# A change to a kernel

A Trainium2 kernel in raw Bass. Each change is traced through the code before it is run; then its result is given, and at the end why.

## The inputs

From the reference program:

~~~python
kernel_name = 'mk_lm_tower_d2_tok_ids768_r4_9cca65'
~~~

The reference program's inputs, by name, type and shape:

~~~text
x: int32 [4, 1024]
L0_tok_embed_matrix: float32 [50257, 192]
L0_attn_W_in: float32 [192, 384]
L0_attn_conv_w: float32 [192, 1, 3]
L0_attn_conv_b: float32 [192]
L0_attn_B: float32 [192, 8]
L0_attn_C: float32 [192, 8]
L0_attn_D: float32 [192]
L0_attn_W_out: float32 [192, 192]
L0_ffn_g1: float32 [192]
L0_ffn_b1: float32 [192]
L0_ffn_g2: float32 [192]
L0_ffn_b2: float32 [192]
L0_ffn_Wr: float32 [192]
L0_ffn_br: float32 []
L0_ffn_Wq: float32 [192, 192]
L0_ffn_bq: float32 [192]
L0_ffn_Wk: float32 [192, 192]
L0_ffn_bk: float32 [192]
L0_ffn_Wv: float32 [192, 192]
L0_ffn_bv: float32 [192]
L0_ffn_Wo: float32 [192, 192]
L0_ffn_bo: float32 [192]
L0_ffn_Wm: float32 [192, 192]
L0_ffn_bm: float32 [192]
L0_ffn_W1: float32 [192, 768]
L0_ffn_bf1: float32 [768]
L0_ffn_W2: float32 [768, 192]
L0_ffn_bf2: float32 [192]
L1_attn_w_attn: float32 [192, 576]
L1_attn_b_attn: float32 [576]
L1_attn_w_proj: float32 [192, 192]
L1_attn_b_proj: float32 [192]
L1_attn_w_mem: float32 [192, 384]
L1_attn_b_mem: float32 [384]
L1_attn_w_alpha: float32 [384, 192]
L1_attn_b_alpha: float32 [192]
L1_attn_memory_features: float32 [1, 100, 192]
L1_ffn_w1: float32 [768, 192]
L1_ffn_g1: float32 [192]
L1_ffn_w2: float32 [192, 768]
L1_ffn_g2: float32 [768]
~~~

## The kernel

This version passes the check below. Parts that the changes do not touch are left out, as marked.

~~~python
from contextlib import ExitStack
import concourse.bass as bass
from concourse import mybir
F32 = mybir.dt.float32
BF16 = mybir.dt.bfloat16
I32 = mybir.dt.int32
ALU = mybir.AluOpType
ACT = mybir.ActivationFunctionType
AX = mybir.AxisListType
P = 128
D = 192
CH = 96
NB = 4
L = 1024
T = L // P
HALF = 512
H = 12
DH = D // H
VW = DH + 1
F = 768
FC = F // P
MS = 100
MSP = 104
NSEL = max(1, int(round(0.15 * L)))
QC = NSEL // 2
QP = 80
MAGIC = 12582912.0
LN_EPS = 1e-5
RMS_EPS = 1e-6
Q_PARTS = (0, 0, 1, 0, 2, 1)
K_PARTS = (0, 1, 0, 2, 0, 1)
KP = 6 * DH
NH = 2
VEC_LINKS = 156
def build(nc, A, out):
    ctx = ExitStack()
    with ctx:
        def sb(name, shape, dt=F32):
            return ctx.enter_context(nc.sbuf_tensor(name, shape, dt))
        def pb(name, shape, dt=F32):
            return ctx.enter_context(nc.psum_tensor(name, shape, dt))
        def sem(name):
            return ctx.enter_context(nc.semaphore(name))
        ident = sb("ident", [P, P])
# ... lines 45 to 77 left out
        ksm = sb("ksm", [KP + 4, H, MSP], BF16)
        vm = sb("vm", [MS, H, VW])
        G = sb("G", [P, T, D])
        X = sb("X", [P, T, D])
        U = sb("U", [P, T, D])
        HP = sb("HP", [P, T, D])
        HS = sb("HS", [P, T, D])
# ... lines 85 to 89 left out
        V = sb("V", [P, T, H, VW])
        XT = sb("XT", [CH + 1, 2, L])
        big = sb("big", [P, T * F + 4])
        XC = big[0:CH, 0:2 * (L + 2)].rearrange("p (c n) -> p c n", c=2)
        XS = big[0:CH, 2052:2052 + 2 * L].rearrange("p (c n) -> p c n", c=2)
        CUM = big[0:CH, 4100:4100 + 2 * L].rearrange("p (c n) -> p c n", c=2)
        hid = big[:, 0:FC * L].rearrange("p (f n) -> p f n", f=FC)
        BT = big[0:CH, 0:2 * L].rearrange("p (c n) -> p c n", c=2)
        HG = big[:, 0:T * F].rearrange("p (t f) -> p t f", t=T)
        rawq = sb("rawq", [P, H * L // 2])
        QS = rawq[0:KP + 4, :].bitcast(BF16).rearrange("p (h n) -> p h n", h=H)
        Y1 = rawq[0:CH, 0:2 * L].rearrange("p (c n) -> p c n", c=2)
        Z = rawq[0:CH, 2 * L:4 * L].rearrange("p (c n) -> p c n", c=2)
        PSEL = rawq[:, 4 * L:4 * L + T * 2 * QP].rearrange("p (t n) -> p t n", t=T)
        KS = sb("KS", [KP + 4, H, L], BF16)
        QS0 = sb("QS0", [KP + 4, H, 2 * QP], BF16)
        spl0 = sb("spl0", [CH, 3, 2, 2 * QP], BF16)
        R1 = sb("R1", [CH, 2, HALF])
        E = sb("E", [P, 3, L])
        spl = E[0:CH, :, :].rearrange("p a n -> p (a n)").bitcast(BF16).rearrange("p (a c n) -> p a c n", a=3, c=2)
        E0 = E[:, :, :].rearrange("p a n -> p (a n)")[:, 0:2 * T * 2 * QP].rearrange("p (a n) -> p a n", a=2)
        srow = sb("srow", [P, L])
        PT = rawq[:, 0:2 * L].rearrange("p (q n) -> p q n", q=2)
        XQ = rawq[:, 0:768].bitcast(BF16).rearrange("p (t d) -> p t d", t=T)
        XQT = rawq[0:CH, 768:1792].bitcast(BF16).rearrange("p (c n) -> p c n", c=2)
        HQ = rawq[:, 2560:3328].bitcast(BF16)
        HQT = rawq[:, 1792:2560].bitcast(BF16).rearrange("p (t f) -> p t f", t=2)
        NTS = sb("NTS", [CH + 1, 2, 2 * QP])
        CX = sb("CX", [QP, 2, D])
        CXT = sb("CXT", [CH + 1, 2, 2 * QP])
        ATS = sb("ATS", [QP, 2, D])
# ... lines 121 to 125 left out
        junk = sb("junk", [P, L])
# ... lines 127 to 129 left out
        nm = sb("nm", [P, T, 2])
        nms = sb("nms", [P, 2, T, 2, 2], BF16)
        rec = sb("rec", [P, 2 * T])
# ... lines 133 to 139 left out
        memt = sb("memt", [CH + 1, 2, MS])
        memn = sb("memn", [MS, D])
        splm = sb("splm", [CH, 3, 2, MSP], BF16)
        ST = [pb("ST0", [P, 2 * HALF]), pb("ST1", [P, 2 * HALF])]
        S = [pb("S0", [P, HALF]), pb("S1", [P, HALF])]
        PV = pb("PV", [P, HALF])
        MT = pb("MT", [P, 2 * HALF], BF16)
        MTf = MT[:, :].bitcast(F32)
        ring4 = [ST[0][:, 0:HALF], ST[0][:, HALF:2 * HALF], ST[1][:, 0:HALF], ST[1][:, HALF:2 * HALF]]
        O = [PV[:, :], MTf]
        scr_k = nc.dram_tensor("scr_k", (3, D, L), BF16, kind="Internal").ap()
        scr_q = nc.dram_tensor("scr_q", (3, D, L), BF16, kind="Internal").ap()
        scr_q0 = nc.dram_tensor("scr_q0", (3, D, 2 * QP), BF16, kind="Internal").ap()
        scr_m = nc.dram_tensor("scr_m", (3, D, MSP), BF16, kind="Internal").ap()
        names = """loaded consts tokens gathered stats rstd xnorm turned evac inproj inproj_out conv silu
            gated outproj h1 logit expz score srow_turned srow_copied picks rank_turned pt gathersel nts
            proj hi resid mid lo vproj vcopied units reduced rowmax mturned mcopied st0 ex0 pv0 ctx ctxn
# ... lines 157 to 162 left out
        def cm(w, p=CH):
            return w.rearrange("(c p) n -> p c n", p=p)
        def stack(scr, c, part):
            return scr[part, c * CH:(c + 1) * CH, :].rearrange("(h p) n -> p h n", p=DH)
        loads = []
        @block.sync
        def _(sp):
            n = [0]
            def load(dst, src):
                sp.dma_start(dst, src, allow_slow_non_contiguous=True).then_inc(s["loaded"], 16)
                n[0] += 1
# ... lines 174 to 192 left out
            load(memn[:], A["L1_attn_memory_features"][0])
# ... lines 194 to 205 left out
            def restack(b, src, scr, dst, parts, group, kw, kr, uses, use):
                for c in range(2):
                    sp.wait_ge(s["lo"], b * 14 + group + 2 * c + 2)
                    sp.dma_start(scr[:, c * CH:(c + 1) * CH, :].rearrange("a r n -> r a n"), src[:, :, c, :]).then_inc(s[kw[c]], 16)
                for c in range(2):
                    sp.wait_ge(s[kw[c]], (b * uses + use + 1) * 16)
                    for j in range(6):
                        sp.dma_start(dst[DH * j:DH * j + DH, 6 * c:6 * c + 6, :], stack(scr, c, parts[j])).then_inc(s[kr[c]], 16)
# ... lines 214 to 224 left out
        LOADED = loads[0] * 16
        @block.gpsimd
        def _(g):
            k = [0]
            def link(ins):
                k[0] += 1
                ins.then_inc(s["plink"], 1)
                g.wait_ge(s["plink"], k[0])
            made = [0]
            def const(ins):
                made[0] += 1
                ins.then_inc(s["consts"], 1)
                g.wait_ge(s["consts"], made[0])
# ... lines 238 to 248 left out
            const(g.memset(V[:, :, :, DH:VW], 1.0))
            const(g.memset(vm[:, :, DH:VW], 1.0))
            const(g.memset(NTS[CH:CH + 1, :, :], 1.0))
            const(g.memset(CXT[CH:CH + 1, :, :], 1.0))
            const(g.memset(memt[CH:CH + 1, :, :], 1.0))
            const(g.memset(splm[:], 0.0))
# ... lines 255 to 261 left out
            def rsqrt(dst, src, eps):
                link(g.tensor_scalar(tp[:], src, eps, None, ALU.add))
                return g.tensor_tensor(dst, tp[:], neghalf[:], ALU.pow)
            def inverse_deviation(b, n, second=None):
                g.wait_ge(s["stats"], b * 5 + n + 1)
                ins = rsqrt(rn[:], mv[:, :, 1], LN_EPS)
                if second is None:
                    ins.then_inc(s["rstd"], 1)
                    return
                link(ins)
                link(g.tensor_tensor(tp[:], mv[:, :, 1], rn[:], ALU.mult))
                link(g.tensor_tensor(rnn[:], tp[:], rn[:], ALU.mult))
                link(rsqrt(rnn[:], rnn[:], second))
                g.tensor_tensor(rnn[:], rnn[:], rn[:], ALU.mult).then_inc(s["rstd"], 1)
# ... lines 276 to 292 left out
        def _(pe):
# ... lines 294 to 322 left out
            def turn(b, job, src, ready, counts):
                for i in range(4):
                    half, c = i // 2, i % 2
                    if c == 0:
                        pe.wait_ge(s[ready], b * counts[0] + counts[1 + half])
                    pe.wait_ge(s["evac"], b * 28 + 4 * job + i + 1)
                    for t in range(4):
                        ins = nc.tensor.transpose(S[i % 2][0:CH, t * P:(t + 1) * P], src[:, 4 * half + t, c * CH:(c + 1) * CH], ident[:])
                    ins.then_inc(s["turned"], 1)
            def rows(dst, lhs, w, cs, bias):
                n = len(cs)
                for i, (x, wt, c) in enumerate(cs):
                    r = CH + (1 if bias and c == 1 else 0)
                    ins = nc.tensor.matmul(dst, x[0:r], wt[0:r], start=i == 0, stop=i == n - 1)
                return ins
            def project(b, group, w, off, src, width, spans):
                i = group
                for m in range(2):
                    for j in range(spans):
                        if i >= 4:
                            pe.wait_ge(s["resid"], b * 14 + i - 3)
                        for c in range(2):
                            r = CH + c
                            ins = nc.tensor.matmul(ring4[i % 4][0:CH, 0:width], w[0:r, c, off + m * CH:off + (m + 1) * CH],
                                                   src[0:r, c, j * width:(j + 1) * width], start=c == 0, stop=c == 1)
                        ins.then_inc(s["proj"], 1)
                        i += 1
            def values(b, use, w, off):
                for i in range(4):
                    n = 4 * use + i
                    if i >= 2:
                        pe.wait_ge(s["vcopied"], b * 8 + n - 1)
                    for t in (2 * i, 2 * i + 1):
                        for c in range(2):
                            r = CH + c
                            ins = nc.tensor.matmul(O[i % 2][:, (t % 2) * D:(t % 2 + 1) * D], XT[0:r, c, t * P:(t + 1) * P],
                                                   w[0:r, c, off:off + D], start=c == 0, stop=c == 1)
                    ins.then_inc(s["vproj"], 1)
            with pe.Fori(0, NB) as b:
# ... lines 362 to 414 left out
                def units0(h):
                    for u in range(4):
                        n = 4 * h + u
                        pe.wait_ge(s["reduced"], b * 264 + n + 1)
                        nc.tensor.matmul(S[n % 2][0:QP, :], QS0[0:KP, h, (u // 2) * QP:(u // 2 + 1) * QP],
                                         KS[0:KP, h, (u % 2) * HALF:(u % 2 + 1) * HALF], start=True, stop=True).then_inc(s["units"], 1)
                def maxrow0(h):
                    pe.wait_ge(s["rowmax"], b * 24 + h + 1)
                    pe.wait_ge(s["mcopied"], b * 24 + h + 1)
                    for q in range(2):
                        ins = nc.tensor.transpose(MT[KP:KP + 2, q * QP:(q + 1) * QP], nms[0:QP, h % 2, q, 0, :], identb[0:QP, 0:QP])
                    ins.then_inc(s["mturned"], 1)
                def exps0(h):
                    pe.wait_ge(s["mcopied"], b * 24 + h + 2)
                    for i in range(3):
                        n = 3 * h + i
                        pe.wait_ge(s["ex0"], b * 36 + n + 1)
                        for kt in range(3 * i, min(3 * i + 3, T)):
                            ins = nc.tensor.matmul(ring4[n % 4][:, (kt - 3 * i) * 2 * QP:(kt - 3 * i + 1) * 2 * QP], KS[0:KP + 2, h, kt * P:(kt + 1) * P],
                                                   QS0[0:KP + 2, h, :], start=True, stop=True)
                        ins.then_inc(s["st0"], 1)
                def pv0(h):
                    pe.wait_ge(s["ex0"], b * 36 + 3 * h + 3 + 4)
                    for q in range(2):
                        for kt in range(T):
                            ins = nc.tensor.matmul(PV[0:QP, q * H * VW + h * VW:q * H * VW + (h + 1) * VW], E0[:, h % 2, kt * 2 * QP + q * QP:kt * 2 * QP + (q + 1) * QP],
                                                   V[:, kt, h, :], start=kt == 0, stop=kt == T - 1)
                    ins.then_inc(s["pv0"], 1)
                pe.wait_ge(s["q0r"], b * 192 + 192)
                pe.wait_ge(s["kr0"], b * 192 + 96)
                pe.wait_ge(s["vcopied"], b * 8 + 4)
                pe.wait_ge(s["resid"], b * 14 + 6)
                units0(0)
                units0(1)
# ... lines 449 to 460 left out
                pe.wait_ge(s["ctxn"], b * 1 + 1)
# ... lines 462 to 509 left out
                def unit(n):
                    h, u = n // 18, n % 18
                    pe.wait_ge(s["reduced"], b * 264 + 48 + n + 1)
                    if u < 16:
                        ins = nc.tensor.matmul(S[n % 2][:, :], QS[0:KP, h, (u // 2) * P:(u // 2 + 1) * P], KS[0:KP, h, (u % 2) * HALF:(u % 2 + 1) * HALF],
                                               start=True, stop=True)
                    else:
                        for t in range(4):
                            qt = 4 * (u - 16) + t
                            ins = nc.tensor.matmul(S[n % 2][:, t * MSP:t * MSP + MS], QS[0:KP, h, qt * P:(qt + 1) * P], ksm[0:KP, h, 0:MS], start=True, stop=True)
                    ins.then_inc(s["units"], 1)
                def maxrow(h):
                    pe.wait_ge(s["rowmax"], b * 24 + 12 + h + 1)
                    pe.wait_ge(s["mcopied"], b * 24 + 12 + h + 1)
                    for t in range(T):
                        ins = nc.tensor.transpose(MT[KP:KP + 4, t * P:(t + 1) * P], nms[:, h % 2, t, :, :].rearrange("p a c -> p (a c)"), identb[:])
                    ins.then_inc(s["mturned"], 1)
                def scores(i):
                    h, kt = i // 9, i % 9
                    pe.wait_ge(s["exps"], b * 108 + i + 1)
                    if kt == 0:
                        pe.wait_ge(s["mcopied"], b * 24 + 12 + h + 2)
                    keys, m = (KS[0:KP + 4, h, kt * P:(kt + 1) * P], P) if kt < T else (ksm[0:KP + 4, h, 0:MS], MS)
                    for half in range(NH):
                        ins = nc.tensor.matmul(ST[i % 2][0:m, half * HALF:(half + 1) * HALF], keys, QS[0:KP + 4, h, half * HALF:(half + 1) * HALF],
                                               start=True, stop=True)
                    ins.then_inc(s["stile"], 1)
                def weigh(i):
                    h, kt = i // 9, i % 9
                    pe.wait_ge(s["exps"], b * 108 + i + 3)
                    if kt == 0:
                        pe.wait_ge(s["normed"], b * 12 + h + 1)
                    for qt in range(T):
                        if kt < T:
                            ins = nc.tensor.matmul(PV[:, qt * VW:(qt + 1) * VW], E[:, i % 3, qt * P:(qt + 1) * P], V[:, kt, h, :],
                                                   start=(kt == 0 and qt == 0), stop=kt == T - 1, skip_group_check=True)
                        else:
                            ins = nc.tensor.matmul(PV[:, (T + qt) * VW:(T + qt + 1) * VW], E[0:MS, i % 3, qt * P:(qt + 1) * P], vm[:, h, :],
                                                   start=False, stop=True, skip_group_check=True)
                    ins.then_inc(s["pv"], 1)
                pe.wait_ge(s["kr0"], b * 192 + 192)
                pe.wait_ge(s["qr0"], b * 96 + 96)
                pe.wait_ge(s["vcopied"], b * 8 + 8)
                pe.wait_ge(s["mr"], 192)
                pe.wait_ge(s["resid"], b * 14 + 14)
                for n in range(36):
                    unit(n)
                maxrow(0)
                for i in range(9 * H):
                    h, kt = i // 9, i % 9
                    scores(i)
                    if h + 2 == 6 and kt == 0:
                        pe.wait_ge(s["kr1"], b * 192 + 192)
                        pe.wait_ge(s["qr1"], b * 96 + 96)
                    if h + 2 < H:
                        unit(36 + 2 * i)
                        unit(36 + 2 * i + 1)
                    if i >= 1:
                        weigh(i - 1)
                    if kt == 4 and h + 1 < H:
                        maxrow(h + 1)
                weigh(9 * H - 1)
                turn(b, 4, U, "normed", (12, 13, 13))
                turn(b, 5, HP, "normed", (12, 13, 13))
# ... lines 574 to 626 left out
        def _(act):
            A_ = nc.scalar.activation
# ... lines 629 to 642 left out
            def evac(b, job, dst, scale=None, bias=None):
                for i in range(4):
                    half, c = i // 2, i % 2
                    act.wait_ge(s["turned"], b * 28 + 4 * job + i + 1)
                    o = dst[0:CH, c, half * HALF:(half + 1) * HALF]
                    if scale is None:
                        ins = A_(o, S[i % 2][0:CH, :], ACT.Copy)
                    else:
                        ins = A_(o, S[i % 2][0:CH, :], ACT.Identity, scale=cols[:, c, scale:scale + 1], bias=cols[:, c, bias:bias + 1])
                    ins.then_inc(s["evac"], 1)
            def cut(b, group, dst, width, spans, waits=None):
                def mid(i):
                    m, j = (i - group) // spans, (i - group) % spans
                    act.wait_ge(s["resid"], b * 14 + i + 1)
                    A_(dst[:, 1, m, j * width:(j + 1) * width], R1[:, i % 2, 0:width], ACT.Copy).then_inc(s["mid"], 1)
                for i in range(group, group + 2 * spans):
                    m, j = (i - group) // spans, (i - group) % spans
                    act.wait_ge(s["proj"], b * 14 + i + 1)
                    A_(dst[:, 0, m, j * width:(j + 1) * width], ring4[i % 4][0:CH, 0:width], ACT.Copy).then_inc(s["hi"], 1)
                    if i > group:
                        mid(i - 1)
                mid(group + 2 * spans - 1)
            def vcopy(b, use):
                for i in range(4):
                    act.wait_ge(s["vproj"], b * 8 + 4 * use + i + 1)
                    A_(V[:, 2 * i:2 * i + 2, :, 0:DH], O[i % 2][:, 0:2 * D].rearrange("p (t h d) -> p t h d", t=2, h=H), ACT.Copy).then_inc(s["vcopied"], 1)
            with act.Fori(0, NB) as b:
                evac(b, 0, XT)
                for i in range(8):
                    m, half = i // 2, i % 2
                    act.wait_ge(s["inproj"], b * 8 + i + 1)
                    if m < 2:
                        A_(XC[:, m, 2 + half * HALF:2 + (half + 1) * HALF], ring4[i % 4][0:CH, :], ACT.Copy).then_inc(s["inproj_out"], 1)
                    else:
                        A_(Z[:, m - 2, half * HALF:(half + 1) * HALF], ring4[i % 4][0:CH, :], ACT.Silu).then_inc(s["inproj_out"], 1)
# ... lines 678 to 691 left out
                def mcopy0(h):
                    act.wait_ge(s["mturned"], b * 24 + h + 1)
                    A_(QS0[KP:KP + 2, h, :], MT[KP:KP + 2, 0:2 * QP], ACT.Copy).then_inc(s["mcopied"], 1)
# ... lines 695 to 697 left out
                for h in range(H):
                    for i in range(3):
                        n = 3 * h + i
                        w = (3 if i < 2 else 2) * 2 * QP
                        act.wait_ge(s["st0"], b * 36 + n + 1)
                        act.wait_ge(s["pv0"], b * H + h + 1)
                        A_(E0[:, h % 2, i * 6 * QP:i * 6 * QP + w], ring4[n % 4][:, 0:w], ACT.Exp, scale=float(DH) ** -0.5).then_inc(s["ex0"], 1)
                    if h + 1 < H:
                        mcopy0(h + 1)
                act.wait_ge(s["ctxt"], b + 1)
                A_(CXT[0:CH, :, :], ST[0][0:CH, 0:4 * QP].rearrange("p (c n) -> p c n", c=2), ACT.Copy).then_inc(s["ctxtc"], 1)
                act.wait_ge(s["att"], b + 1)
                A_(ATS[:, :, :], ST[1][0:QP, 0:2 * D].rearrange("p (q d) -> p q d", q=2), ACT.Copy).then_inc(s["atts"], 1)
                evac(b, 2, XT, 4, 5)
                for i in range(12):
# ... lines 713 to 722 left out
                def mcopy(h):
                    act.wait_ge(s["mturned"], b * 24 + 12 + h + 1)
                    A_(QS[KP:KP + 4, h, :], MT[KP:KP + 4, :], ACT.Copy).then_inc(s["mcopied"], 1)
                mcopy(0)
                for i in range(9 * H):
                    h, kt = i // 9, i % 9
                    m = P if kt < T else MS
                    act.wait_ge(s["stile"], b * 108 + i + 1)
                    act.wait_ge(s["pv"], b * 108 + i + 1)
                    A_(E[0:m, i % 3, :], ST[i % 2][0:m, :], ACT.Exp).then_inc(s["exps"], 1)
                    if kt == 5 and h + 1 < H:
                        mcopy(h + 1)
                evac(b, 4, XT)
                evac(b, 5, BT)
                for i in range(4):
                    act.wait_ge(s["alpha"], b * 4 + i + 1)
                    if i >= 2:
                        act.wait_ge(s["fusedx"], b * 4 + i - 1)
                    A_(e2[:, i % 2, :, :], O[i % 2][:, 0:2 * D].rearrange("p (t d) -> p t d", t=2), ACT.Exp, scale=-1.0).then_inc(s["alphae"], 1)
                evac(b, 6, XT)
                for i in range(4):
# ... lines 744 to 760 left out
        def _(ve):
# ... lines 762 to 764 left out
            def link(ins):
                k[0] += 1
                ins.then_inc(s["vlink"], 1)
                if at["b"] is None:
                    ve.wait_ge(s["vlink"], k[0])
                else:
                    ve.wait_ge(s["vlink"], at["b"] * VEC_LINKS + at["base"] + k[0])
            v.memset(nmp[:], 0.0).then_inc(s["reduced"], 2)
            v.memset(nm[:], 0.0).then_inc(s["normed"], 1)
            v.memset(nms[:].rearrange("p a t c d -> p (a t c d)"), 0.0).then_inc(s["mcopied"], 1)
            v.memset(rec[:], 0.0).then_inc(s["ex0"], 4)
            v.memset(e2[:, 0, 0, 0:8], 0.0).then_inc(s["exps"], 2)
            v.memset(e2[:, 0, 0, 8:16], 0.0).then_inc(s["pv"], 3)
            v.memset(e2[:, 0, 0, 16:24], 0.0).then_inc(s["pv0"], 2)
            v.memset(CX[:, 0, 0:8], 0.0).then_inc(s["stored"], 16)
            ve.wait_ge(s["consts"], 15)
            ve.wait_ge(s["loaded"], LOADED)
            link(v.tensor_tensor(bmat[:], bmat[:], cmat[:], ALU.mult))
            link(v.tensor_reduce(cols[:, :, 6], bmat[:], AX.X, ALU.add))
            ve.wait_ge(s["hi"], 1)
            kmem = S[1][0:CH, 0:2 * P].rearrange("p (c n) -> p c n", c=2)[:, :, 0:MS]
            res = R1[:, 0, 0:2 * MSP].rearrange("p (c n) -> p c n", c=2)[:, :, 0:MS]
            v.tensor_tensor(res, kmem, splm[:, 0, :, 0:MS], ALU.subtract).then_inc(s["pd"], 1)
            ve.wait_ge(s["pa"], 3)
            v.tensor_tensor(splm[:, 2, :, 0:MS], res, splm[:, 1, :, 0:MS], ALU.subtract).then_inc(s["pd"], 1)
# ... lines 790 to 803 left out
            def stats(b, n, src):
                for t in range(T):
                    ins = v.bn_stats(st[:, t, :], src[:, t, :])
                link(ins)
                v.memset(rec[:, 0:1], 0.0)
                for t in range(T):
                    ins = v.bn_aggr(mv[:, t, :], st[:, t, :])
                ins.then_inc(s["stats"], 1)
                ve.wait_ge(s["rstd"], b * 5 + n + 1)
            def normalise(job, src, scale):
                for t in range(T):
                    ins = v.tensor_scalar(X[:, t, :], src[:, t, :], mv[:, t, 0:1], scale[:, t:t + 1], ALU.subtract, ALU.mult)
                    if t % 4 == 3:
                        ins.then_inc(s["xnorm"], 1)
            def cut(b, group, dst, width, spans):
                def low(i):
                    m, j = (i - group) // spans, (i - group) % spans
                    ve.wait_ge(s["mid"], b * 14 + i + 1)
                    v.tensor_tensor(dst[:, 2, m, j * width:(j + 1) * width], R1[:, i % 2, 0:width], dst[:, 1, m, j * width:(j + 1) * width],
                                    ALU.subtract).then_inc(s["lo"], 1)
                for i in range(group, group + 2 * spans):
                    m, j = (i - group) // spans, (i - group) % spans
                    ve.wait_ge(s["hi"], b * 14 + i + 2)
                    if i >= 2:
                        ve.wait_ge(s["lo"], b * 14 + i - 1)
                    v.tensor_tensor(R1[:, i % 2, 0:width], ring4[i % 4][0:CH, 0:width], dst[:, 0, m, j * width:(j + 1) * width],
                                    ALU.subtract).then_inc(s["resid"], 1)
                    if i > group:
                        low(i - 1)
                low(group + 2 * spans - 1)
            with ve.Fori(0, NB) as b:
# ... lines 835 to 896 left out
                def chain(h, n, rows, tiles, kinds):
                    if n > 0:
                        ve.wait_ge(s["rowmax"], b * 24 + n)
                    link(v.tensor_reduce(nm[0:rows, 0:tiles, 0:1], nmp[0:rows, 0:tiles, :], AX.X, ALU.max, negate=True))
                    link(v.tensor_copy(nms[0:rows, h % 2, 0:tiles, 0:kinds, 0], nm[0:rows, 0:tiles, 0:kinds]))
                    v.tensor_tensor(nms[0:rows, h % 2, 0:tiles, 0:kinds, 1], nm[0:rows, 0:tiles, 0:kinds], nms[0:rows, h % 2, 0:tiles, 0:kinds, 0],
                                    ALU.subtract).then_inc(s["rowmax"], 1)
                for h in range(H):
                    for u in range(4):
                        n = 4 * h + u
                        ve.wait_ge(s["units"], b * 264 + n + 1)
                        v.tensor_reduce(nmp[0:QP, u // 2, u % 2:u % 2 + 1], S[n % 2][0:QP, :], AX.X, ALU.max).then_inc(s["reduced"], 1)
                    ve.wait_ge(s["reduced"], b * 264 + 4 * h + 6)
                    if h >= 2:
                        ve.wait_ge(s["mturned"], b * 24 + h - 1)
                    chain(h, h, QP, 2, 1)
                ve.wait_ge(s["pv0"], b * H + H + 2)
                ctxv = PV[0:QP, 0:2 * H * VW].rearrange("p (q h d) -> p q h d", q=2, h=H)
                for q in range(2):
                    link(v.reciprocal(rec[0:QP, 0:H], ctxv[:, q, :, DH]))
                    ins = v.tensor_tensor(CX[:, q, :].rearrange("p (h d) -> p h d", h=H), ctxv[:, q, :, 0:DH],
                                          rec[0:QP, 0:H].unsqueeze(2).to_broadcast([QP, H, DH]), ALU.mult)
                    if q == 0:
                        link(ins)
                ins.then_inc(s["ctxn"], 1)
                for t in range(T):
                    ve.wait_ge(s["mixed"], b * 8 + t + 1)
# ... lines 924 to 938 left out
                def unit(n):
                    h, u = n // 18, n % 18
                    ve.wait_ge(s["units"], b * 264 + 48 + n + 1)
                    if u < 16:
                        v.tensor_reduce(nmp[:, u // 2, u % 2:u % 2 + 1], S[n % 2][:, :], AX.X, ALU.max).then_inc(s["reduced"], 1)
                    else:
                        j = 4 * (u - 16)
                        if j == 0:
                            ve.wait_ge(s["rowmax"], b * 24 + H + h)
                        v.tensor_reduce(nm[:, j:j + 4, 1], S[n % 2][:, 0:4 * MSP].rearrange("p (t n) -> p t n", t=4)[:, :, 0:MS], AX.X, ALU.max,
                                        negate=True).then_inc(s["reduced"], 1)
                def norm(h):
                    ve.wait_ge(s["pv"], b * 108 + 9 * h + 9 + 3)
                    pvv = PV[:, 0:2 * T * VW].rearrange("p (t d) -> p t d", d=VW)
                    ve.wait_ge(s["normed"], b * 12 + h + 1)
                    link(v.reciprocal(rec[:], pvv[:, :, DH]))
                    for dst, j in ((U, 0), (HP, T)):
                        ins = v.tensor_tensor(dst[:, :, h * DH:(h + 1) * DH], pvv[:, j:j + T, 0:DH],
                                              rec[:, j:j + T].unsqueeze(2).to_broadcast([P, T, DH]), ALU.mult)
                    ins.then_inc(s["normed"], 1)
                for h in range(H):
                    for u in range(18):
                        unit(18 * h + u)
                        if u == 2 and h >= 3:
                            norm(h - 3)
                    ve.wait_ge(s["reduced"], b * 264 + 48 + 18 * h + 18 + 2)
                    if h >= 2:
                        ve.wait_ge(s["mturned"], b * 24 + 12 + h - 1)
                    else:
                        ve.wait_ge(s["mturned"], b * 24 + 12)
                    chain(h, H + h, P, T, 2)
                for h in range(H - 3, H):
                    norm(h)
                ve.wait_ge(s["normed"], b * 12 + 13)
# ... lines 973 to 1007 left out
                def store(i):
                    ve.wait_ge(s["bout"], b * 8 + 2 * i + 2)
                    for t in (2 * i, 2 * i + 1):
                        ins = v.scalar_tensor_tensor(out=HS[:, t, :], in0=O[i % 2][:, (t % 2) * D:(t % 2 + 1) * D], scalar=gsc[:, t:t + 1], in1=HS[:, t, :],
                                                     op0=ALU.mult, op1=ALU.add)
                    ins.then_inc(s["outs"], 1)
# ... lines 1014 to 1022 left out
_INS = ['x', 'L0_tok_embed_matrix', 'L0_attn_W_in', 'L0_attn_conv_w', 'L0_attn_conv_b', 'L0_attn_B', 'L0_attn_C', 'L0_attn_D',
# ... lines 1024 to 1028 left out
def kernel(**inputs):
# ... lines 1030 to 1035 left out
    for name in _INS:
        a = _np.ascontiguousarray(inputs[name])
        arrays[f"in_{name}_dram"] = a
        aps[name] = nc.dram_tensor(f"in_{name}_dram", a.shape, _mybir.dt.from_np(a.dtype), kind="ExternalInput").ap()
    out = nc.dram_tensor("out_0_dram", (NB, L, D), _mybir.dt.float32, kind="ExternalOutput").ap()
# ... lines 1041 to 1044 left out
~~~

## The check

Each version is built for the chip and then run in the instruction-level simulator with its race detector on. The run must end, and the outputs must be finite and agree with the reference within bounds. A version can fail by a data race, a semaphore race, a deadlock, NaN or inf, wrong values, a read of memory that it has not written, or a refusal by the build. The simulator fills memory that was never written with NaN and refuses most reads of bytes that still belong to an earlier tile.

## Change 1, to the kernel above

~~~diff
--- before.py
+++ after.py
@@ -16,7 +16,7 @@
 HALF = 512
 H = 12
 DH = D // H
-VW = DH + 1
+VW = 32
 F = 768
 FC = F // P
 MS = 100
@@ -31,7 +31,29 @@
 K_PARTS = (0, 1, 0, 2, 0, 1)
 KP = 6 * DH
 NH = 2
-VEC_LINKS = 156
+STEPS = 5
+NSTEP = H * NH * STEPS
+SCORE_UNITS = 18
+UNITS0 = 4 * H
+VEC_LINKS = 170
+def plan_units():
+    first = [("max", h, u) for h in range(2) for u in range(SCORE_UNITS)]
+    steps = []
+    for i in range(NSTEP):
+        h, j = i // 10, i % 10
+        units = []
+        if h + 2 < H and j < 9:
+            units += [("max", h + 2, 2 * j), ("max", h + 2, 2 * j + 1)]
+        if j == 7:
+            units.append(("ctx", h, 0))
+        if j == 2 and h > 0:
+            units.append(("ctx", h - 1, 1))
+        steps.append(units)
+    return first, steps, [("ctx", H - 1, 1)]
+FIRST_UNITS, STEP_UNITS, LAST_UNITS = plan_units()
+ALL_UNITS = FIRST_UNITS + sum(STEP_UNITS, []) + LAST_UNITS
+NUNITS = UNITS0 + len(ALL_UNITS)
+UNIT_AT = {u: UNITS0 + n for n, u in enumerate(ALL_UNITS)}
 def build(nc, A, out):
     ctx = ExitStack()
     with ctx:
@@ -104,7 +126,9 @@
         KS = sb("KS", [KP + 4, H, L], BF16)
         QS0 = sb("QS0", [KP + 4, H, 2 * QP], BF16)
         spl0 = sb("spl0", [CH, 3, 2, 2 * QP], BF16)
-        R1 = sb("R1", [CH, 2, HALF])
+        acc_out = sb("acc_out", [P, 2, HALF])
+        acc0 = acc_out[:, 0, 0:3 * 2 * QP]
+        R1 = acc_out[0:CH, :, :]
         E = sb("E", [P, 3, L])
         spl = E[0:CH, :, :].rearrange("p a n -> p (a n)").bitcast(BF16).rearrange("p (a c n) -> p a c n", a=3, c=2)
         E0 = E[:, :, :].rearrange("p a n -> p (a n)")[:, 0:2 * T * 2 * QP].rearrange("p (a n) -> p a n", a=2)
@@ -137,9 +161,9 @@
         gsc = sb("gsc", [P, T])
         ss = sb("ss", [P, T])
         wsum = sb("wsum", [P, 2])
-        memt = sb("memt", [CH + 1, 2, MS])
-        memn = sb("memn", [MS, D])
-        splm = sb("splm", [CH, 3, 2, MSP], BF16)
+        memt = junk[0:CH + 1, 0:2 * MS].rearrange("p (c n) -> p c n", c=2)
+        memn = junk[0:MS, 2 * P:2 * P + D]
+        splm = srow[0:CH, 0:3 * MSP].bitcast(BF16).rearrange("p (a c n) -> p a c n", a=3, c=2)
         ST = [pb("ST0", [P, 2 * HALF]), pb("ST1", [P, 2 * HALF])]
         S = [pb("S0", [P, HALF]), pb("S1", [P, HALF])]
         PV = pb("PV", [P, HALF])
@@ -153,7 +177,7 @@
         scr_m = nc.dram_tensor("scr_m", (3, D, MSP), BF16, kind="Internal").ap()
         names = """loaded consts tokens gathered stats rstd xnorm turned evac inproj inproj_out conv silu
             gated outproj h1 logit expz score srow_turned srow_copied picks rank_turned pt gathersel nts
-            proj hi resid mid lo vproj vcopied units reduced rowmax mturned mcopied st0 ex0 pv0 ctx ctxn
+            proj hi resid mid lo vproj vcopied units reduced rowmax mturned mcopied acc0 ctxr accout st0 ex0 pv0 ctx ctxn
             ctxt ctxtc att atts pooled pooledv mixin mixed merged hidden gelu ffn h2 stile exps pv normed
             alpha alphae fusedx fproj h3 quant qturned qcopied bhid bgelu hss hrms hquant hturned hcopied
             bout outs stored vlink plink xpose pp pa pd kw0 kw1 kr0 kr1 qw0 qw1 qr0 qr1 q0w q0r mw mr""".split()
@@ -190,7 +214,7 @@
             load(bf2[:], A["L0_ffn_bf2"].rearrange("(a n) -> a n", a=1))
             load(g1bc[:], A["L1_ffn_g1"].partition_broadcast(P))
             load(g2bc[:], A["L1_ffn_g2"].partition_broadcast(P))
-            load(memn[:], A["L1_attn_memory_features"][0])
+            load(memn, A["L1_attn_memory_features"][0])
             load(XT[0:CH, :, 0:2 * D], cm(A["L1_attn_w_mem"]))
             load(XT[CH:CH + 1, 1, 0:2 * D], A["L1_attn_b_mem"].rearrange("(a n) -> a n", a=1))
             load(X[:, 0:FC, :], cm(A["L1_ffn_w1"], P))
@@ -246,12 +270,14 @@
             const(g.tensor_copy(slot[:], slot_i[:]))
             link(g.iota(rowslot_i[:], pattern=[[QC, 2]], base=0, channel_multiplier=1))
             const(g.tensor_copy(rowslot[:], rowslot_i[:]))
-            const(g.memset(V[:, :, :, DH:VW], 1.0))
-            const(g.memset(vm[:, :, DH:VW], 1.0))
+            link(g.memset(V[:], 0.0))
+            const(g.memset(V[:, :, :, DH:DH + 1], 1.0))
+            link(g.memset(vm[:], 0.0))
+            const(g.memset(vm[:, :, DH:DH + 1], 1.0))
             const(g.memset(NTS[CH:CH + 1, :, :], 1.0))
             const(g.memset(CXT[CH:CH + 1, :, :], 1.0))
-            const(g.memset(memt[CH:CH + 1, :, :], 1.0))
-            const(g.memset(splm[:], 0.0))
+            const(g.memset(junk[CH:CH + 1, 0:2 * MS], 1.0))
+            const(g.memset(srow[:], 0.0))
             link(g.memset(KS[KP:KP + 4, :, :], 0.0))
             const(g.memset(KS[KP:KP + 2, :, :], 1.0))
             link(g.memset(ksm[KP:KP + 4, :, :], 1.0))
@@ -415,7 +441,7 @@
                 def units0(h):
                     for u in range(4):
                         n = 4 * h + u
-                        pe.wait_ge(s["reduced"], b * 264 + n + 1)
+                        pe.wait_ge(s["reduced"], b * NUNITS + n + 1)
                         nc.tensor.matmul(S[n % 2][0:QP, :], QS0[0:KP, h, (u // 2) * QP:(u // 2 + 1) * QP],
                                          KS[0:KP, h, (u % 2) * HALF:(u % 2 + 1) * HALF], start=True, stop=True).then_inc(s["units"], 1)
                 def maxrow0(h):
@@ -435,10 +461,9 @@
                         ins.then_inc(s["st0"], 1)
                 def pv0(h):
                     pe.wait_ge(s["ex0"], b * 36 + 3 * h + 3 + 4)
-                    for q in range(2):
-                        for kt in range(T):
-                            ins = nc.tensor.matmul(PV[0:QP, q * H * VW + h * VW:q * H * VW + (h + 1) * VW], E0[:, h % 2, kt * 2 * QP + q * QP:kt * 2 * QP + (q + 1) * QP],
-                                                   V[:, kt, h, :], start=kt == 0, stop=kt == T - 1)
+                    for kt in range(T):
+                        ins = nc.tensor.matmul(PV[h // 3 * VW:(h // 3 + 1) * VW, (h % 3) * 2 * QP:(h % 3 + 1) * 2 * QP], V[:, kt, h, :],
+                                               E0[:, h % 2, kt * 2 * QP:(kt + 1) * 2 * QP], start=kt == 0, stop=kt == T - 1)
                     ins.then_inc(s["pv0"], 1)
                 pe.wait_ge(s["q0r"], b * 192 + 192)
                 pe.wait_ge(s["kr0"], b * 192 + 96)
@@ -458,6 +483,12 @@
                     if h + 1 < H:
                         maxrow0(h + 1)
                 pv0(H - 1)
+                pe.wait_ge(s["acc0"], b * 1 + 1)
+                for j in range(3):
+                    for q in range(2):
+                        o = (S[0][0:QP, (2 * j + q) * P:(2 * j + q + 1) * P] if j < 2 else S[1][0:QP, q * P:(q + 1) * P])
+                        ins = nc.tensor.transpose(o, acc0[:, j * 2 * QP + q * QP:j * 2 * QP + (q + 1) * QP], ident[:])
+                ins.then_inc(s["ctxr"], 1)
                 pe.wait_ge(s["ctxn"], b * 1 + 1)
                 for c in range(2):
                     for q in range(2):
@@ -507,10 +538,16 @@
                 project(b, 6, wat, D, XT, HALF, 2)
                 project(b, 10, wat, 0, XT, HALF, 2)
                 values(b, 1, wat, 2 * D)
-                def unit(n):
-                    h, u = n // 18, n % 18
-                    pe.wait_ge(s["reduced"], b * 264 + 48 + n + 1)
-                    if u < 16:
+                def unit(what):
+                    n = UNIT_AT[what]
+                    kind, h, u = what
+                    if kind == "ctx":
+                        pe.wait_ge(s["accout"], b * 2 * H + 2 * h + u + 1)
+                    pe.wait_ge(s["reduced"], b * NUNITS + n + 1)
+                    if kind == "ctx":
+                        for t in range(4):
+                            ins = nc.tensor.transpose(S[n % 2][:, t * P:(t + 1) * P], acc_out[:, u, t * P:(t + 1) * P], ident[:])
+                    elif u < 16:
                         ins = nc.tensor.matmul(S[n % 2][:, :], QS[0:KP, h, (u // 2) * P:(u // 2 + 1) * P], KS[0:KP, h, (u % 2) * HALF:(u % 2 + 1) * HALF],
                                                start=True, stop=True)
                     else:
@@ -525,52 +562,55 @@
                         ins = nc.tensor.transpose(MT[KP:KP + 4, t * P:(t + 1) * P], nms[:, h % 2, t, :, :].rearrange("p a c -> p (a c)"), identb[:])
                     ins.then_inc(s["mturned"], 1)
                 def scores(i):
-                    h, kt = i // 9, i % 9
-                    pe.wait_ge(s["exps"], b * 108 + i + 1)
-                    if kt == 0:
+                    h, half, k = i // 10, i // 5 % 2, i % 5
+                    pe.wait_ge(s["exps"], b * NSTEP + i + 1)
+                    if i % 10 == 0:
                         pe.wait_ge(s["mcopied"], b * 24 + 12 + h + 2)
-                    keys, m = (KS[0:KP + 4, h, kt * P:(kt + 1) * P], P) if kt < T else (ksm[0:KP + 4, h, 0:MS], MS)
-                    for half in range(NH):
-                        ins = nc.tensor.matmul(ST[i % 2][0:m, half * HALF:(half + 1) * HALF], keys, QS[0:KP + 4, h, half * HALF:(half + 1) * HALF],
-                                               start=True, stop=True)
+                    queries = QS[0:KP + 4, h, half * HALF:(half + 1) * HALF]
+                    if k < 4:
+                        for kt in (2 * k, 2 * k + 1):
+                            ins = nc.tensor.matmul(ST[i % 2][:, (kt % 2) * HALF:(kt % 2 + 1) * HALF], KS[0:KP + 4, h, kt * P:(kt + 1) * P], queries, start=True, stop=True)
+                    else:
+                        ins = nc.tensor.matmul(ST[i % 2][0:MS, 0:HALF], ksm[0:KP + 4, h, 0:MS], queries, start=True, stop=True)
                     ins.then_inc(s["stile"], 1)
                 def weigh(i):
-                    h, kt = i // 9, i % 9
-                    pe.wait_ge(s["exps"], b * 108 + i + 3)
-                    if kt == 0:
-                        pe.wait_ge(s["normed"], b * 12 + h + 1)
-                    for qt in range(T):
-                        if kt < T:
-                            ins = nc.tensor.matmul(PV[:, qt * VW:(qt + 1) * VW], E[:, i % 3, qt * P:(qt + 1) * P], V[:, kt, h, :],
-                                                   start=(kt == 0 and qt == 0), stop=kt == T - 1, skip_group_check=True)
-                        else:
-                            ins = nc.tensor.matmul(PV[:, (T + qt) * VW:(T + qt + 1) * VW], E[0:MS, i % 3, qt * P:(qt + 1) * P], vm[:, h, :],
-                                                   start=False, stop=True, skip_group_check=True)
+                    h, half, k = i // 10, i // 5 % 2, i % 5
+                    pe.wait_ge(s["exps"], b * NSTEP + i + 3)
+                    if k == 0:
+                        if i:
+                            pe.wait_ge(s["accout"], b * 2 * H + i // 5)
+                        for kt in (0, 1):
+                            ins = nc.tensor.matmul(PV[0:VW, :], V[:, kt, h, :], E[:, i % 3, kt * HALF:(kt + 1) * HALF], start=kt == 0, stop=False)
+                    elif k < 4:
+                        for kt in (2 * k, 2 * k + 1):
+                            ins = nc.tensor.matmul(PV[0:VW, :], V[:, kt, h, :], E[:, i % 3, (kt % 2) * HALF:(kt % 2 + 1) * HALF], start=False, stop=kt == T - 1)
+                    else:
+                        ins = nc.tensor.matmul(PV[VW:2 * VW, :], vm[:, h, :], E[0:MS, i % 3, 0:HALF], start=True, stop=True)
                     ins.then_inc(s["pv"], 1)
                 pe.wait_ge(s["kr0"], b * 192 + 192)
                 pe.wait_ge(s["qr0"], b * 96 + 96)
                 pe.wait_ge(s["vcopied"], b * 8 + 8)
                 pe.wait_ge(s["mr"], 192)
                 pe.wait_ge(s["resid"], b * 14 + 14)
-                for n in range(36):
-                    unit(n)
+                for what in FIRST_UNITS:
+                    unit(what)
                 maxrow(0)
-                for i in range(9 * H):
-                    h, kt = i // 9, i % 9
+                for i in range(NSTEP):
+                    h, j = i // 10, i % 10
                     scores(i)
-                    if h + 2 == 6 and kt == 0:
+                    if h + 2 == 6 and j == 0:
                         pe.wait_ge(s["kr1"], b * 192 + 192)
                         pe.wait_ge(s["qr1"], b * 96 + 96)
-                    if h + 2 < H:
-                        unit(36 + 2 * i)
-                        unit(36 + 2 * i + 1)
+                    for what in STEP_UNITS[i]:
+                        unit(what)
                     if i >= 1:
                         weigh(i - 1)
-                    if kt == 4 and h + 1 < H:
+                    if j == 4 and h + 1 < H:
                         maxrow(h + 1)
-                weigh(9 * H - 1)
-                turn(b, 4, U, "normed", (12, 13, 13))
-                turn(b, 5, HP, "normed", (12, 13, 13))
+                weigh(NSTEP - 1)
+                unit(LAST_UNITS[0])
+                turn(b, 4, U, "reduced", (NUNITS, NUNITS + 2, NUNITS + 2))
+                turn(b, 5, HP, "reduced", (NUNITS, NUNITS + 2, NUNITS + 2))
                 pe.wait_ge(s["evac"], b * 28 + 24 + 2)
                 for i in range(4):
                     if i >= 2:
@@ -666,6 +706,7 @@
                 for i in range(4):
                     act.wait_ge(s["vproj"], b * 8 + 4 * use + i + 1)
                     A_(V[:, 2 * i:2 * i + 2, :, 0:DH], O[i % 2][:, 0:2 * D].rearrange("p (t h d) -> p t h d", t=2, h=H), ACT.Copy).then_inc(s["vcopied"], 1)
+            act.wait_ge(s["mw"], 32)
             with act.Fori(0, NB) as b:
                 evac(b, 0, XT)
                 for i in range(8):
@@ -704,6 +745,8 @@
                         A_(E0[:, h % 2, i * 6 * QP:i * 6 * QP + w], ring4[n % 4][:, 0:w], ACT.Exp, scale=float(DH) ** -0.5).then_inc(s["ex0"], 1)
                     if h + 1 < H:
                         mcopy0(h + 1)
+                act.wait_ge(s["pv0"], b * H + H + 2)
+                A_(acc0, PV[:, 0:3 * 2 * QP], ACT.Copy).then_inc(s["acc0"], 1)
                 act.wait_ge(s["ctxt"], b + 1)
                 A_(CXT[0:CH, :, :], ST[0][0:CH, 0:4 * QP].rearrange("p (c n) -> p c n", c=2), ACT.Copy).then_inc(s["ctxtc"], 1)
                 act.wait_ge(s["att"], b + 1)
@@ -723,15 +766,23 @@
                 def mcopy(h):
                     act.wait_ge(s["mturned"], b * 24 + 12 + h + 1)
                     A_(QS[KP:KP + 4, h, :], MT[KP:KP + 4, :], ACT.Copy).then_inc(s["mcopied"], 1)
+                def out_sums(j):
+                    act.wait_ge(s["pv"], b * NSTEP + STEPS * (j + 1) + 3)
+                    if j >= 2:
+                        act.wait_ge(s["units"], b * NUNITS + UNIT_AT["ctx", (j - 2) // 2, j % 2] + 1)
+                    A_(acc_out[:, j % 2, :], PV[:, :], ACT.Copy).then_inc(s["accout"], 1)
                 mcopy(0)
-                for i in range(9 * H):
-                    h, kt = i // 9, i % 9
-                    m = P if kt < T else MS
-                    act.wait_ge(s["stile"], b * 108 + i + 1)
-                    act.wait_ge(s["pv"], b * 108 + i + 1)
-                    A_(E[0:m, i % 3, :], ST[i % 2][0:m, :], ACT.Exp).then_inc(s["exps"], 1)
-                    if kt == 5 and h + 1 < H:
+                for i in range(NSTEP):
+                    h, k = i // 10, i % 5
+                    m, width = (P, 2 * HALF) if k < 4 else (MS, HALF)
+                    act.wait_ge(s["stile"], b * NSTEP + i + 1)
+                    act.wait_ge(s["pv"], b * NSTEP + i + 1)
+                    A_(E[0:m, i % 3, 0:width], ST[i % 2][0:m, 0:width], ACT.Exp).then_inc(s["exps"], 1)
+                    if k == 0 and i > 0:
+                        out_sums(i // 5 - 1)
+                    if i % 10 == 6 and h + 1 < H:
                         mcopy(h + 1)
+                out_sums(2 * H - 1)
                 evac(b, 4, XT)
                 evac(b, 5, BT)
                 for i in range(4):
@@ -770,7 +821,6 @@
                 else:
                     ve.wait_ge(s["vlink"], at["b"] * VEC_LINKS + at["base"] + k[0])
             v.memset(nmp[:], 0.0).then_inc(s["reduced"], 2)
-            v.memset(nm[:], 0.0).then_inc(s["normed"], 1)
             v.memset(nms[:].rearrange("p a t c d -> p (a t c d)"), 0.0).then_inc(s["mcopied"], 1)
             v.memset(rec[:], 0.0).then_inc(s["ex0"], 4)
             v.memset(e2[:, 0, 0, 0:8], 0.0).then_inc(s["exps"], 2)
@@ -779,6 +829,7 @@
             v.memset(CX[:, 0, 0:8], 0.0).then_inc(s["stored"], 16)
             ve.wait_ge(s["consts"], 15)
             ve.wait_ge(s["loaded"], LOADED)
+            link(v.memset(PV[:, :], 0.0))
             link(v.tensor_tensor(bmat[:], bmat[:], cmat[:], ALU.mult))
             link(v.tensor_reduce(cols[:, :, 6], bmat[:], AX.X, ALU.add))
             ve.wait_ge(s["hi"], 1)
@@ -904,19 +955,20 @@
                 for h in range(H):
                     for u in range(4):
                         n = 4 * h + u
-                        ve.wait_ge(s["units"], b * 264 + n + 1)
+                        ve.wait_ge(s["units"], b * NUNITS + n + 1)
                         v.tensor_reduce(nmp[0:QP, u // 2, u % 2:u % 2 + 1], S[n % 2][0:QP, :], AX.X, ALU.max).then_inc(s["reduced"], 1)
-                    ve.wait_ge(s["reduced"], b * 264 + 4 * h + 6)
+                    ve.wait_ge(s["reduced"], b * NUNITS + 4 * h + 6)
                     if h >= 2:
                         ve.wait_ge(s["mturned"], b * 24 + h - 1)
                     chain(h, h, QP, 2, 1)
-                ve.wait_ge(s["pv0"], b * H + H + 2)
-                ctxv = PV[0:QP, 0:2 * H * VW].rearrange("p (q h d) -> p q h d", q=2, h=H)
-                for q in range(2):
-                    link(v.reciprocal(rec[0:QP, 0:H], ctxv[:, q, :, DH]))
-                    ins = v.tensor_tensor(CX[:, q, :].rearrange("p (h d) -> p h d", h=H), ctxv[:, q, :, 0:DH],
-                                          rec[0:QP, 0:H].unsqueeze(2).to_broadcast([QP, H, DH]), ALU.mult)
-                    if q == 0:
+                ve.wait_ge(s["ctxr"], b + 1)
+                for j in range(3):
+                    src = (S[0][0:QP, j * 2 * P:(j + 1) * 2 * P] if j < 2 else S[1][0:QP, 0:2 * P]).rearrange("p (q a d) -> p q a d", q=2, a=4)
+                    link(v.reciprocal(rec[0:QP, 0:8].rearrange("p (q a) -> p q a", q=2), src[:, :, :, DH]))
+                    for q in range(2):
+                        ins = v.tensor_tensor(CX[:, q, :].rearrange("p (a j d) -> p a j d", a=4, j=3)[:, :, j, :], src[:, q, :, 0:DH],
+                                              rec[0:QP, 4 * q:4 * q + 4].unsqueeze(2).to_broadcast([QP, 4, DH]), ALU.mult)
+                    if j < 2:
                         link(ins)
                 ins.then_inc(s["ctxn"], 1)
                 for t in range(T):
@@ -936,10 +988,20 @@
                 normalise(3, HS, rn)
                 cut(b, 6, spl, HALF, 2)
                 cut(b, 10, spl, HALF, 2)
-                def unit(n):
-                    h, u = n // 18, n % 18
-                    ve.wait_ge(s["units"], b * 264 + 48 + n + 1)
-                    if u < 16:
+                def unit(what):
+                    n = UNIT_AT[what]
+                    kind, h, u = what
+                    ve.wait_ge(s["units"], b * NUNITS + n + 1)
+                    if kind == "ctx":
+                        if h or u:
+                            last = UNIT_AT["ctx", h - 1 + u, 1 - u]
+                            ve.wait_ge(s["reduced"], b * NUNITS + last + 3)
+                        src = S[n % 2][:, :].rearrange("p (t a d) -> p t a d", t=4, a=4)[:, :, 0:2, :]
+                        link(v.reciprocal(rec[:, 0:8].rearrange("p (t a) -> p t a", t=4), src[:, :, :, DH]))
+                        inv = rec[:, 0:8].rearrange("p (t a) -> p t a", t=4)
+                        v.tensor_tensor(U[:, 4 * u:4 * u + 4, h * DH:(h + 1) * DH], src[:, :, 0, 0:DH], inv[:, :, 0:1].to_broadcast([P, 4, DH]), ALU.mult)
+                        v.tensor_tensor(HP[:, 4 * u:4 * u + 4, h * DH:(h + 1) * DH], src[:, :, 1, 0:DH], inv[:, :, 1:2].to_broadcast([P, 4, DH]), ALU.mult).then_inc(s["reduced"], 1)
+                    elif u < 16:
                         v.tensor_reduce(nmp[:, u // 2, u % 2:u % 2 + 1], S[n % 2][:, :], AX.X, ALU.max).then_inc(s["reduced"], 1)
                     else:
                         j = 4 * (u - 16)
@@ -947,29 +1009,13 @@
                             ve.wait_ge(s["rowmax"], b * 24 + H + h)
                         v.tensor_reduce(nm[:, j:j + 4, 1], S[n % 2][:, 0:4 * MSP].rearrange("p (t n) -> p t n", t=4)[:, :, 0:MS], AX.X, ALU.max,
                                         negate=True).then_inc(s["reduced"], 1)
-                def norm(h):
-                    ve.wait_ge(s["pv"], b * 108 + 9 * h + 9 + 3)
-                    pvv = PV[:, 0:2 * T * VW].rearrange("p (t d) -> p t d", d=VW)
-                    ve.wait_ge(s["normed"], b * 12 + h + 1)
-                    link(v.reciprocal(rec[:], pvv[:, :, DH]))
-                    for dst, j in ((U, 0), (HP, T)):
-                        ins = v.tensor_tensor(dst[:, :, h * DH:(h + 1) * DH], pvv[:, j:j + T, 0:DH],
-                                              rec[:, j:j + T].unsqueeze(2).to_broadcast([P, T, DH]), ALU.mult)
-                    ins.then_inc(s["normed"], 1)
-                for h in range(H):
-                    for u in range(18):
-                        unit(18 * h + u)
-                        if u == 2 and h >= 3:
-                            norm(h - 3)
-                    ve.wait_ge(s["reduced"], b * 264 + 48 + 18 * h + 18 + 2)
-                    if h >= 2:
-                        ve.wait_ge(s["mturned"], b * 24 + 12 + h - 1)
-                    else:
-                        ve.wait_ge(s["mturned"], b * 24 + 12)
-                    chain(h, H + h, P, T, 2)
-                for h in range(H - 3, H):
-                    norm(h)
-                ve.wait_ge(s["normed"], b * 12 + 13)
+                    if kind == "max" and u == SCORE_UNITS - 1:
+                        ve.wait_ge(s["reduced"], b * NUNITS + n + 3)
+                        ve.wait_ge(s["mturned"], b * 24 + 12 + max(h - 1, 0))
+                        chain(h, H + h, P, T, 2)
+                for what in ALL_UNITS:
+                    unit(what)
+                ve.wait_ge(s["reduced"], b * NUNITS + NUNITS + 2)
                 for i in range(4):
                     ve.wait_ge(s["alphae"], b * 4 + i + 1)
                     e = e2[:, i % 2, :, :]
~~~

### Trace

1. Hunks in order.
- VW 17→32, STEPS=5, NSTEP=120, `plan_units`, NUNITS, VEC_LINKS 156→170.
- R1 becomes a view of new `acc_out` [128,2,512]; `acc0` is its slot 0, columns 0:480.
- memt and memn move into `junk`, splm into `srow`.
- New semaphores acc0, ctxr, accout.
- gpsimd zeroes V, vm and srow; ones go to column 16.
- `pv0` turned round, output in PV quadrants; six transposes into S.
- `unit`, `scores`, `weigh` and their driver loops rewritten; `turn` waits on "reduced".
- ACT: `mw` wait, `acc0` copy, `out_sums`, new exp loop.
- DVE: nm memset with its "normed" increment removed, PV memset added, CX and U/HP normalisation rewritten.

2. Counts. FIRST has 36 units. Steps with h+2<12 and j<9 give 10·9·2=180. "ctx" units: 12 at j==7, 11 at j==2, 1 last. Total 240, so NUNITS=288. PE increments "units" 48+240 times. DVE increments "reduced" 48+240 times, plus 2 before the loop, so `(NUNITS, NUNITS + 2, NUNITS + 2)` asks for exactly the full count.

3. Does VEC_LINKS agree? Old links in touched code: 24 chains·2=48, ctx 3, norm 12, total 63, leaving 93 elsewhere. New: 48, ctx 2+2+1=5, ctx units 24, total 77. 93+77=170.

4. Phase-0 geometry. `PV[h // 3 * VW:...]` starts at partition 0, 32, 64 or 96; columns end at 3·160=480, inside one bank. Does a later `start` harm an earlier head? The Trainium skill's PSUM page says first_mm clears bits over bank × quadrant, not data, and each head's eight matmuls finish before the next head's. Heads h=3a+j land in quadrant a, block j, matching `"p (a j d) -> p a j d", a=4, j=3`. Lhs V is [128,32] and rhs E0 [128,160], both fp32 SBUF.

5. `A_(acc0, PV[:, 0:3 * 2 * QP])` waits pv0 ≥ b·12+14 with 2 preset, hence all 12 heads. All 128 partitions of those columns were written. PE waits acc0 ≥ b+1, transposes [128,80] to [80,128] at S[0] columns 0..511 and S[1] 0..255. DVE waits ctxr ≥ b+1. Was S still being read? `maxrow0(11)` waits rowmax, which follows the last DVE reductions.

6. rec reuse there: `link(ins)` for j<2 covers the second product, and the VectorE queue is FIFO, so the first is finished too. Column 16 is the denominator, made of ones in V.

7. R1 aliasing. acc0 overwrites R1 slot 0. Its last reader before is DVE `low(4)`; DVE then issues the reductions behind rowmax, mturned and pv0, so ACT is behind it. The next `cut` writes R1 after DVE's ctxr wait, hence after the transposes read acc0. `out_sums(0)` is likewise behind the mturned chain from DVE. Next iteration's R1 writes follow the DVE's wait on the last ctx unit.

8. First trips of the main loop. exps is preset 2 and pv preset 3. scores(0), scores(1) proceed; ACT exp(0) needs pv≥1. weigh(0) waits exps≥3, exp(0) done. exp(3) waits pv≥4, weigh(0) done, freeing E slot 0. scores(2) waits exps≥3, freeing ST[0].

9. Half switch. PE step 5: scores(5), units, weigh(4) on exps≥7. ACT: exp(5), then `out_sums(0)` waits pv≥8, meaning weigh(0..4). PE step 6: weigh(5) waits accout≥1. scores(6) needs exps≥7 only, already met. No cycle. PE thus never writes PV while ACT reads it, which the PSUM page requires by bank.

10. ctx units. ("ctx",0,0) sits at step 7 and waits accout≥1, available since ACT passed exp(5), which needed scores(5) and weigh(2). `weigh(6)` follows it in PE order, yet ACT does not need it for out_sums(0). ("ctx",0,1) at step 12 waits accout≥2, from ACT step 10, which needs weigh(9), issued at PE step 10. out_sums(2), at ACT step 15, waits units for ("ctx",0,0): issued at step 7. Last: out_sums(23) waits pv 120+3 and ctx(10,1) at step 112; then the last unit waits accout≥24. It closes.

11. S slots: unit n waits reduced ≥ n+1 with 2 preset, so unit n−2 has been read. A ctx unit increments once, on its second product, keeping that count. rec in ctx units waits `last + 3`: for (1,0) last is (0,1); for (0,1) last is (0,0), i.e. that unit's own increment.

12. Does the chain stall? chain(h) follows ("max",h,17), at step 10(h−2)+8. maxrow(h) is at step 10(h−1)+4, later. mcopy(h) is at ACT step 10(h−1)+6, before scores(10h), whose wait 12+h+2 equals preset 1 + 12 + (h+1). chain(h) waits mturned for h−2, issued long before. The DVE list follows the PE issue list exactly.

13. Values and NaN. out_sums copies all of PV, though quadrants 2 and 3 are not written in this phase. Do they hold NaN, which a transpose would carry through? `link(v.memset(PV[:, :], 0.0))` fills every column first, columns 480:512 included, and later contents are finite. Quadrants 0 and 1 are rewritten each half. In S, a=0 is main and a=1 memory, with column 16 the sum; U and HP get tokens 4u+t. This matches the old U/HP split, and vm's padding is zeroed.

14. Removed initialisers. nm column 0 is reduced before each copy; column 1 is written by units 16 and 17 before a kinds=2 chain. Waits on "normed" in the printed code are gone with it.

15. Overlaps in prologue scratch. memt takes junk columns 0:200, memn 256:448: disjoint. splm is 3·104 words =624 bf16. The vm memset is now wider; the memt ones row comes after it on gpsimd behind `const` waits, and the biased memory projection feeding vm reads that row. ACT waits mw≥32 before its loop. Other prologue users of junk, srow or PV (PE prologue) are left out; nothing printed conflicts.

16. Space: V +5760, vm +720, minus memt 800, memn 768, splm 1248: +3664 bytes. Printed tensors sum to about 165 KB; the rest is left out, so no total can be formed.

17. Weighing. Nothing printed fails. The riskiest new access is ACT's full-bank read of PV beside PE's next half, closed by `pe.wait_ge(s["accout"], b * 2 * H + i // 5)`; the NaN risk is closed by the PV memset. Residual doubt lies in unseen prologue uses and space. Forecast: it should pass.

Verdict before the run: it passes the check (chance of passing: 80 in 100).

### Result

The version passed the check.

## Why change 1 passed

A near version read memory that it had not written, or went out of bounds:

~~~text
RuntimeError: Attempt to read data for psum tensor PV (id: 5) accessed memory that's partially uninitialized
~~~

From that version to this one:

~~~diff
--- before.py
+++ after.py
@@ -830,4 +830,5 @@
             ve.wait_ge(s["consts"], 15)
             ve.wait_ge(s["loaded"], LOADED)
+            link(v.memset(PV[:, :], 0.0))
             link(v.tensor_tensor(bmat[:], bmat[:], cmat[:], ALU.mult))
             link(v.tensor_reduce(cols[:, :, 6], bmat[:], AX.X, ALU.add))
~~~

The place that could most easily break is `A_(acc_out[:, j % 2, :], PV[:, :], ACT.Copy)`, which reads 128 partitions by 512 columns. In the main phase `weigh` writes only `PV[0:VW, :]` and `PV[VW:2 * VW, :]`, partitions 0 to 63.

Partitions 64 to 127 hold what earlier code left. `pv0` covers all four quadrants, but only columns 0:480. `values` goes through `O[0]`, columns 0:384. No printed matmul therefore writes columns 480:512 of partitions 64 to 127. The copy `A_(acc0, PV[:, 0:3 * 2 * QP], ACT.Copy)` stops at column 480 and meets only written bytes.

`link(v.memset(PV[:, :], 0.0))`, issued once before the loop, gives the remaining columns a value. The near version differs by that line alone, and its message names `PV` as `partially uninitialized`. The message does not name the reader; `out_sums(0)` in the first iteration is the likely one.

The deciding rule comes from the message: an ACT copy must find every byte that it reads written, even where the result is not used. Here the DVE takes only `[:, :, 0:2, :]` after the transpose.

The other risk, ACT reading the bank while PE starts the next half, is closed by `pe.wait_ge(s["accout"], b * 2 * H + i // 5)`. The PSUM page calls such an overlap a bank collision.

On a chip. No chip run of this version is shown, and a pass in the simulator leaves that open.

The trace in hindsight. The forecast was right. Step 13 decided it: it asked what quadrants 2 and 3 hold and closed on the PV memset, "columns 480:512 included". It expected NaN carried through the transpose; the near run was stopped earlier, at a read of PV itself.

Recounted: 36+180+24=240 units, NUNITS 288, 93+77=170 links, and +3664 bytes per partition.

Steps 15 and 16 rested partly on left-out lines: the prologue users of `junk`, `srow` and `PV`, and the full space total. The pass settles both for the build and the simulator.

To carry over. When a change turns a PSUM result round so that matmuls fill only some partitions, but one copy still takes the whole bank, list every partition and column that copy reads and find an earlier write for each, including the columns beyond the widest matmul.
